# A change to a kernel

A Trainium2 kernel in raw Bass. Each change is traced through the code before it is run; then its result is given, and at the end why.

## The inputs

From the reference program:

~~~python
kernel_name = 'mk_seq_postln_d1_jaxref_r8_8e675a'
~~~

The reference program's inputs, by name, type and shape:

~~~text
L0_attn_x: float32 [4, 512, 256]
L0_attn_Wq: float32 [256, 256]
L0_attn_bq: float32 [256]
L0_attn_Wk: float32 [256, 256]
L0_attn_bk: float32 [256]
L0_attn_Wv: float32 [256, 256]
L0_attn_bv: float32 [256]
L0_attn_Wo: float32 [256, 256]
L0_attn_bo: float32 [256]
L0_ffn_w_gate: float32 [256, 8]
L0_ffn_w_gate_up: float32 [8, 256, 256]
L0_ffn_w_down: float32 [8, 128, 256]
L0_ffn_w_sh_gate_up: float32 [256, 1024]
L0_ffn_w_sh_down: float32 [512, 256]
~~~

## The kernel

This version passes the check below. Parts that the changes do not touch are left out, as marked.

~~~python
from contextlib import ExitStack
import numpy as np
import concourse.bass as bass
from concourse import mybir
F32 = mybir.dt.float32
F32R = mybir.dt.float32r
BF16 = mybir.dt.bfloat16
I32 = mybir.dt.int32
U32 = mybir.dt.uint32
ALU = mybir.AluOpType
ACT = mybir.ActivationFunctionType
AX = mybir.AxisListType
P = 128
NB, SEQ, D = 4, 512, 256
KD = D // P
NH, DH = 16, 16
HB = P // DH
NE, TOPK, IM, IS = 8, 2, 128, 512
CS = IS // P
TB = SEQ // P
T = NB * TB
TOK = NB * SEQ
NT = -(-((TOK * TOPK + NE * (P - 1)) // P) // 4) * 4
REG = TOK + P
SPARE = NE * REG
EPS_ATT, EPS_LN = 1e-6, 1e-5
AW = KD * 2 * D + KD * D + KD * D
WKV, WQ, WO = 0, KD * 2 * D, KD * 2 * D + KD * D
SH_GU = 0
SH_DN = SH_GU + KD * 2 * IS
EX = SH_DN + CS * D
EX_W = KD * 2 * IM + D
FW = EX + NE * EX_W
CHUNK = 512
NCH = FW // CHUNK
TAG = 2
HEAT = 12
DT = D + TAG
UNIT = 2
EARLY_B = 2
AHEAD = 2
RING = 4
WORD_TILES = 8
WORDS = NT // WORD_TILES
NTW = NT + RING
E_BITS = (NE - 1).bit_length()
C_ID, C_BLK = 0, P
C_HEAD = C_BLK + P
C_DEC = C_HEAD + HB
C_EPS = C_DEC + TB
C_IOTA = C_EPS + TB
C_TRI = C_IOTA + NE
C_TILE = C_TRI + P
C_TOK = C_TILE + NTW
C_FILL = C_TOK + T
NC_ = C_FILL + TAG
def build(nc, xT, x, watt, batt, bq, wffn, wgate, consts, out):
    x_scat = nc.dram_tensor("x_slots", [SPARE + P, DT], F32).ap()
    y_scat = nc.dram_tensor("y_pairs", [2 * TOK, D], F32).ap()
    ctx = ExitStack()
    with ctx:
        def sb(name, shape, dt=F32):
            return ctx.enter_context(nc.sbuf_tensor(name, shape, dt))
        def sem(name):
            return ctx.enter_context(nc.semaphore(name))
        cst = sb("cst", [P, NC_])
        tri = sb("tri", [P, P], BF16)
        ones = sb("ones", [P, P], BF16)
        heat = sb("heat", [P, 512], BF16)
        one_f = sb("one_f", [P, P], F32R)
        b_row = sb("b_row", [P, 3 * D], F32R)
# ... lines 72 to 103 left out
        top_i = sb("top_i", [P, T, 8], U32)
        ix_f = sb("ix_f", [P, T, TOPK])
        hot = sb("hot", [P, TOPK, T * NE])
        hot_m = sb("hot_m", [P, T * NE], BF16)
        pos = sb("pos", [P, T * NE])
        slot_f = sb("slot_f", [P, TOPK, T])
        slot = sb("slot", [P, TOPK, T], U32)
        w_top = sb("w_top", [P, TOPK, T])
        wtmp = sb("wtmp", [P, 3, T])
        base = sb("base", [P, NB + 1, NE])
        pad_row = sb("pad_row", [P, NE], I32)
        row_f = sb("row_f", [P, 2, NTW])
        row_i = sb("row_i", [P, NTW], I32)
        cnt = sb("cnt", [P, 6, NE])
        cnt_i = sb("cnt_i", [P, 2, NE], I32)
        te_c, te_n = (k_sb[:, 2 * n:2 * n + 2, :].rearrange("p a d -> p (a d)")[:, 0:NTW * NE].rearrange(
            "p (t e) -> p t e", e=NE) for n in range(2))
        te_f = sb("te_f", [P, NTW])
        dst = sb("dst", [P, NT], U32)
        te_w = sb("te_w", [1, WORDS])
        te_i = sb("te_i", [1, WORDS], I32)
        b_raw = k_sb[:, 0:3, :].rearrange("p a d -> p (a d)")
        fill = sb("fill", [P, DT])
        diag = stage[:, :, :].rearrange("p a (t n) -> p (a t) n", n=P).rearrange("p (t j) n -> p t j n", j=TOPK)
        sg, hf = xt_raw[:, 0], xt_raw[:, 1]
        hh_hi = xt_hi[:, :, :, :].rearrange("p a k n -> p (a k) n")
        hh_lo = xt_lo[:, :, :, :].rearrange("p a k n -> p (a k) n")
        def hh(b):
            if b % 2 == 0:
                return hh_hi, hh_lo
            return tuple(w[:, :].rearrange("p (c n) -> p c n", c=CS) for w in (wa_hi, wa_lo))
        xg = o_sb
        ey = x1_t[:, :, :].rearrange("p k (a n) -> p (k a) n", a=2)
# ... lines 137 to 139 left out
        def xe_bank(u):
            return bank[(4, 7, 6, 3)[u]][:, 0:KD * P]
        eg = q_t[:, 0, 0:2 * IM].rearrange("p (a n) -> p a n", a=2)
        eh = q_t[:, 1, 0:2 * IM].rearrange("p (a n) -> p a n", a=2)
        def homes(o):
            return o.rearrange("p (n i j d) -> p n i j d", n=1, i=UNIT, j=TOPK, d=D)
        free = [homes(k_sb[:, :, :].rearrange("p t d -> p (t d)")),
                homes(v_sb[:, :, :, :].rearrange("p t k n -> p (t k n)")[:, 0:TB * D]),
                homes(x1_t[:, :, :].rearrange("p k n -> p (k n)")),
                homes(q_t[:, :, :].rearrange("p k n -> p (k n)")),
                homes(o_sb[:, :, :].rearrange("p t d -> p (t d)")[:, 0:TB * D])]
        n_pair = len(free)
        pair = [free[n % n_pair][:, 0] for n in range(T // UNIT)]
        ident = cst[:, C_ID:C_ID + P]
        blk = cst[:, C_BLK:C_BLK + P]
        headm = cst[:, C_HEAD:C_HEAD + HB]
        bank = [ctx.enter_context(nc.psum_tensor(f"bank{i}", [P, 512], F32)) for i in range(8)]
        lg_bank = bank[7][:, 0:TB * NE]
        h_bank, y_bank = bank[2], bank[5]
        def last_sum(t):
            return bank[(4, 7, 0, 1)[t]][:, 0:D]
        first_bank = [bank[n] for n in (0, 1, 4, 5)]
        def x1t_bank(b, m):
            return bank[(4, 6)[m]] if b == NB - 1 else bank[2 + m]
        names = """
            heat_ready b_cleared ones_ready bf_ready bias_in bias_ready cst_in small_in
# ... lines 166 to 178 left out
        S = {n: sem(n) for n in names}
        xg_in = [sem(f"xg_in{u}") for u in range(RING)]
        ey_st = [sem(f"ey_st{u}") for u in range(RING)]
        pair_in = [sem(f"pair_in{n}") for n in range(T // UNIT)]
        xt_in = [S["xt_in0"], S["xt_in1"]]
        stage_in = [S["stage_in0"], S["stage_in1"]]
        def rstd(g, link, h):
            va, y, m = nw[:, h, 0, :], nw[:, h, 1, :], nw[:, h, 3, :]
            link(g.tensor_scalar(va, mv[:, h, :, 1], EPS_LN, None, ALU.add),
                 g.tensor_scalar(m, mv[:, h, :, 0], -1.0, None, ALU.mult))
            link(g.tensor_tensor(y, va, power[:, h, :], ALU.pow))
            return g.tensor_tensor(m, m, y, ALU.mult)
        block = ctx.enter_context(nc.Block())
        @block.sync
        def _(sp):
            def load_xt(b):
                sp.dma_start(xt_raw[:, b % 2], xT[b].rearrange("p (k n) -> p k n", k=KD)).then_inc(xt_in[b % 2], 16)
            def load_res(b):
                sp.dma_start(x1[:, b * TB:(b + 1) * TB, 0:D], x[b].rearrange("(t p) d -> p t d", p=P)
                             ).then_inc(S[f"res_in{b}"], 16)
# ... lines 199 to 209 left out
            def load_chunk(i):
                if i >= 2:
                    sp.wait_ge(S["wf_split"], 2 * (i - 1))
                sp.dma_start(stage[:, i % 2, :], wffn[:, i * CHUNK:(i + 1) * CHUNK]).then_inc(stage_in[i % 2], 16)
# ... lines 214 to 223 left out
                    b = 2 if i == 2 else 3
                    sp.wait_ge(S["xhi_ready"], b - 1)
                    if b == 2:
                        sp.wait_ge(S["xlo_first"], 1)
                    else:
                        sp.wait_ge(S["xlo_ready"], 1)
                    sp.wait_ge(S["kv_mm"], TB)
                    load_xt(b)
                load_chunk(i)
            sp.wait_ge(S["pads_out"], 1)
            for e in range(NE):
                pad = sp.value_load(pad_row[0:1, e:e + 1], min_val=0, max_val=SPARE - P)
                sp.dma_start(x_scat[bass.ds(pad, P), :], fill[:, :]).then_inc(S["pads_in"], 16)
            for b in range(NB):
                sp.wait_ge(S[f"scattered{b}"], 16 * TOPK * TB)
            sp.wait_ge(S["pads_in"], 16 * NE)
            sp.wait_ge(S["spare_in"], 16)
            sp.wait_ge(S["rows_out"], 1)
            def load_tile(j, u):
                if j >= RING:
                    sp.wait_ge(S["xe_lo_out"], j - RING + 1)
                row = sp.value_load(row_i[0:1, RING - 1 + j:RING + j], min_val=0, max_val=SPARE)
                sp.dma_start(xg[:, u, :], x_scat[bass.ds(row, P), :]).then_inc(xg_in[u], 16)
            for j in range(NT):
                load_tile(j, j % RING)
            for u in range(RING):
                sp.wait_ge(ey_st[u], 16 * (NT // RING))
            for n in range(T // UNIT):
                if n >= n_pair:
                    sp.wait_ge(S["acc_out"], UNIT * (n - n_pair + 1))
                rows = slice(2 * n * UNIT * P, 2 * (n + 1) * UNIT * P)
                sp.dma_start(pair[n].rearrange("p i j d -> p i (j d)"),
                             y_scat[rows, :].rearrange("(i p j) d -> p i (j d)", p=P, j=TOPK)).then_inc(pair_in[n], 16)
            def store(b, t, tiles):
                sp.dma_start(out[b].rearrange("(t p) d -> p t d", p=P)[:, t:t + tiles, :],
                             x1[:, b * TB + t:b * TB + t + tiles, 0:D]).then_inc(S["stored"], 16)
            for b in range(NB - 1):
                for t in (0, 2):
                    sp.wait_ge(S["fin_out"], b * TB + t + 2)
                    store(b, t, 2)
            for t, tiles in ((0, 2), (2, 1), (3, 1)):
                sp.wait_ge(S["fin_last_out"], t + tiles)
                store(NB - 1, t, tiles)
            sp.wait_ge(S["stored"], 16 * (2 * NB + 1))
        @block.tensor
        def _(pe):
            mm = nc.tensor.matmul
            def split3(o, w_hi, w_lo, m_hi, m_lo, start, stop, **more):
                mm(o, w_hi, m_hi, start=start, stop=False, **more)
                mm(o, w_hi, m_lo, start=False, stop=False, **more)
                return mm(o, w_lo, m_hi, start=False, stop=stop, **more)
            def proj_kv(b, t):
                i = b * TB + t
# ... lines 277 to 302 left out
            def k_t_v(b):
                pe.wait_ge(S["kv_out"], TB * (b + 1))
                if b >= 1:
                    pe.wait_ge(S["ot_hi_out"], KD * (b - 1) + 1)
                    pe.wait_ge(S["ot_lo_out"], KD * (b - 1) + 1)
                for m in range(KD):
                    o = bank[4][:, m * (P + 1):(m + 1) * (P + 1)]
                    for t in range(TB):
                        last = mm(o, k_sb[:, t, m * P:(m + 1) * P], v_sb[:, t, m, :],
                                  start=(t == 0), stop=(t == TB - 1))
                last.then_inc(S["kvp_mm"], 1)
# ... lines 314 to 339 left out
            def proj_o(b):
                def home(t):
                    return bank[5 + t % 2][:, 0:D]
                def bias(t):
                    mm(home(t), one_f[:, :], b_row[:, 2 * D:3 * D], start=True, stop=False)
                def product(t, k):
                    c = slice(t * P, (t + 1) * P)
                    w = slice(WO + k * D, WO + (k + 1) * D)
                    return split3(home(t), ot_hi[:, k, c], ot_lo[:, k, c], wa_hi[:, w], wa_lo[:, w], False, k == KD - 1)
                bias(0)
                bias(1)
# ... lines 351 to 364 left out
            def x1_transposed(b):
                pe.wait_ge(S["x1_out"], TB * (b + 1))
                if b < NB - 2:
                    pe.wait_ge(S["q_out"], KD * (b + 3))
                for t in range(TB):
                    for m in range(KD):
                        last = nc.tensor.transpose(x1t_bank(b, m)[:, t * P:(t + 1) * P],
                                                   x1[:, b * TB + t, m * P:(m + 1) * P], ident)
                last.then_inc(S["x1t_mm"], 1)
            def router(b):
                pe.wait_ge(S["x1f_out"], KD * (b + 1))
                pe.wait_ge(S["ot_lo_out"], KD * min(b + 2, NB))
                if b >= 1:
                    pe.wait_ge(S["lg_out"], b)
                for t in range(TB):
                    for k in range(KD):
                        last = mm(lg_bank[:, t * NE:(t + 1) * NE], x1_t[:, k, t * P:(t + 1) * P], wg_sb[:, k, :],
                                  start=(k == 0), stop=(k == KD - 1))
                last.then_inc(S["lg_mm"], 1)
            def ranks(b):
                pe.wait_ge(S["hot_out"], b + 1)
                if b == 0:
                    pe.wait_ge(S["bf_ready"], 1)
                if b >= 2:
                    pe.wait_ge(S["r_out"], T)
                    pe.wait_ge(S["base_out"], b)
                o = bank[4 if b < 2 else 5][:, 0:(TB + 1) * NE]
                h = hot_m[:, b * TB * NE:(b + 1) * TB * NE]
                mm(o[:, 0:TB * NE], tri[:, :], h, start=True, stop=False, skip_group_check=True)
                for s in range(1, TB + 1):
                    last = mm(o[:, s * NE:], ones[:, :], h[:, 0:(TB + 1 - s) * NE], start=False, stop=(s == TB),
                              skip_group_check=True)
                last.then_inc(S["rank_mm"], 1)
            def shared_gu(b, c, part=None, ks=range(KD)):
                i = b * CS + c
                if c == 0:
                    pe.wait_ge(S["x1hi_out"], KD * (b + 1))
                    pe.wait_ge(S["x1lo_out"], KD * (b + 1))
                if i >= 2:
                    pe.wait_ge(S["sh_out"], i - 1)
                for g in range(2) if part is None else (part,):
                    o = bank[2 * (i % 2) + g][:, :]
                    for k in ks:
                        w = slice(SH_GU + k * 2 * IS + g * IS + c * P, SH_GU + k * 2 * IS + g * IS + (c + 1) * P)
                        last = split3(o, wf_hi[:, w], wf_lo[:, w], x1t_hi[:, b, k, :], x1t_lo[:, b, k, :],
                                      k == 0, k == KD - 1)
                if part != 0 and ks[-1] == KD - 1:
                    last.then_inc(S["sgu_mm"], 1)
            words = []
            def experts_word():
                q = len(words)
                words.append(pe.value_load(te_i[0:1, q:q + 1], min_val=0, max_val=(1 << (E_BITS * WORD_TILES)) - 1))
            def expert_of(j):
                return pe.snap((words[j // WORD_TILES] >> (E_BITS * (j % WORD_TILES))) & (NE - 1))
            def last_rows(t):
                i = T - TB + t
                o = last_sum(t)
                if t == 2:
                    pe.wait_ge(S["sh_out"], NB * CS - 1)
                pe.wait_ge(pair_in[i // UNIT], 16)
                for j in range(TOPK):
                    mm(o, diag[:, t, j, :], pair[i // UNIT][:, i % UNIT, j, :], start=(j == 0), stop=False)
                mm(o, ident, x1[:, i, 0:D], start=False, stop=False)
            def shared_dn(b, h):
                if h == 0:
                    pe.wait_ge(S["shh_out"], CS * (b + 1))
                    pe.wait_ge(S["shl_out"], CS * (b + 1))
                if b in (1, 2):
                    pe.wait_ge(S["sres_out"], 2 * (b - 1) + h + 1)
                m_hi, m_lo = hh(b)
                for t in (2 * h, 2 * h + 1):
                    o = last_sum(t) if b == NB - 1 else bank[5 + h][:, (t % 2) * D:(t % 2 + 1) * D]
                    for c in range(CS):
                        w = slice(SH_DN + c * D, SH_DN + (c + 1) * D)
                        n = slice(t * P, (t + 1) * P)
                        last = split3(o, m_hi[:, c, n], m_lo[:, c, n], wf_hi[:, w], wf_lo[:, w],
                                      c == 0 and b < NB - 1, c == CS - 1)
                    if b == NB - 1 or t % 2:
                        last.then_inc(S["sdn_mm"], 1)
            def first_kv():
                def product(t, k):
                    mm(first_bank[t][:, :], xt_raw[:, 0, k, t * P:(t + 1) * P],
                       wa_raw[:, WKV + k * 2 * D:WKV + (k + 1) * 2 * D], start=(k == 0), stop=False)
                def bias(t):
                    mm(first_bank[t][:, :], one_f[:, :], b_row[:, 0:2 * D], start=False, stop=True
                       ).then_inc(S["kv_mm"], 1)
# ... lines 451 to 475 left out
            for b in range(NB):
# ... lines 477 to 496 left out
                else:
                    pe.wait_ge(S["kv_out"], T)
                    pe.wait_ge(S["wf_split"], 2 * (EX // CHUNK))
                    shared_gu(0, 0, part=0)
                    attend(b, range(0, 2))
                    shared_gu(0, 0, part=1)
                    ranks(b - 2)
                    x1_transposed(b - 1)
                    attend(b, range(2, TB))
                    pe.wait_ge(S["x1f_out"], KD * (NB - 1))
                    shared_gu(0, 1, part=0)
                    o_transposed(b)
                    shared_gu(0, 1, part=1)
                    shared_gu(0, 2, part=0)
                    proj_o(b)
                if b >= 1:
                    router(b - 1)
            shared_gu(0, 2, part=1)
            shared_gu(0, 3)
            ranks(NB - 2)
            shared_gu(1, 0)
            x1_transposed(NB - 1)
            shared_gu(1, 1)
            router(NB - 1)
            shared_gu(1, 2)
            ranks(NB - 1)
            shared_gu(1, 3)
            pe.wait_ge(S["base_out"], NB)
            shared_dn(0, 0)
            shared_dn(0, 1)
            pe.wait_ge(S["te_out"], 1)
            shared_gu(2, 0, part=0)
            experts_word()
            shared_gu(2, 0, part=1)
            experts_word()
            shared_dn(1, 0)
            shared_dn(1, 1)
            def e_transposed(j, u, rounds):
                pe.wait_ge(xg_in[u], 16 * rounds)
                o = xe_bank(u)
                for k in range(KD):
                    last = nc.tensor.transpose(o[:, k * P:(k + 1) * P], xg[:, u, k * P:(k + 1) * P], ident)
                last.then_inc(S["xt_e_mm"], 1)
            ex_hi, ex_lo = (o[:, EX:].rearrange("p (e n) -> p e n", e=NE) for o in (wf_hi, wf_lo))
            def e_gate_up(j, u, e):
                pe.wait_ge(S["xe_lo_out"], j + 1)
                o = bank[u % 2][:, 0:2 * IM]
                for k in range(KD):
                    n = slice(k * 2 * IM, (k + 1) * 2 * IM)
                    last = split3(o, xe_hi[:, u, k, :], xe_lo[:, u, k, :], ex_hi[:, bass.ds(e, 1), n],
                                  ex_lo[:, bass.ds(e, 1), n], k == 0, k == KD - 1)
                last.then_inc(S["egu_mm"], 1)
            def e_h_transposed(j, u):
                pe.wait_ge(S["eh_out"], j + 1)
                if j >= 1:
                    pe.wait_ge(S["he_lo_out"], j)
                nc.tensor.transpose(h_bank[:, 0:P], eh[:, u % 2, :], ident).then_inc(S["eht_mm"], 1)
            def e_down(j, u, e, later=None):
                if j == NT - 1:
                    pe.wait_ge(S["he_lo_out"], NT)
                if j >= 1:
                    pe.wait_ge(S["ey_out"], j)
                w_hi, w_lo = (w[:, bass.ds(e, 1), KD * 2 * IM:] for w in (ex_hi, ex_lo))
                mm(y_bank[:, 0:D], he_hi[:, u % 2, :], w_hi, start=True, stop=False)
                mm(y_bank[:, 0:D], he_hi[:, u % 2, :], w_lo, start=False, stop=False)
                e = expert_of(later) if later is not None else None
                mm(y_bank[:, 0:D], he_lo[:, u % 2, :], w_hi, start=False, stop=True).then_inc(S["ey_mm"], 1)
                return e
            pe.wait_ge(S["wf_split"], 2 * NCH)
            expert = [expert_of(0), expert_of(1), expert_of(2)]
            shared_gu(2, 1, part=0, ks=[0])
            experts_word()
            shared_gu(2, 1, part=0, ks=[1])
            experts_word()
            e_transposed(0, 0, 1)
            e_transposed(1, 1, 1)
            shared_gu(2, 1, part=1, ks=[0])
            experts_word()
            shared_gu(2, 1, part=1, ks=[1])
            pe.wait_ge(S["sres_out"], EARLY_B * 2)
            e_transposed(2, 2, 1)
            e_gate_up(0, 0, expert[0])
            e_gate_up(1, 1, expert[1])
            pe.wait_ge(S["sh_out"], EARLY_B * CS + AHEAD)
            e_transposed(3, 3, 1)
            e_h_transposed(0, 0)
            e_transposed(4, 0, 2)
            e_gate_up(2, 2, expert[2])
            e_h_transposed(1, 1)
            expert.append(e_down(0, 0, expert[0], 3))
            for s in range(2, NT + 1):
                if s + 3 < NT:
                    e_transposed(s + 3, (s + 3) % RING, (s + 3) // RING + 1)
                if s + 1 < NT:
                    e_gate_up(s + 1, (s + 1) % RING, expert[s + 1])
                if s >= NT - 1:
                    shared_gu(2, AHEAD, part=0, ks=[s - (NT - 1)])
                if s < NT:
                    e_h_transposed(s, s % RING)
                expert.append(e_down(s - 1, (s - 1) % RING, expert[s - 1], s + 2 if s + 2 < NT else None))
            shared_gu(2, AHEAD, part=1)
            pe.wait_ge(S["he_lo_out"], NT)
            for c in range(AHEAD + 1, CS):
                shared_gu(2, c)
            shared_gu(3, 0)
            pe.wait_ge(S["ey_out"], NT)
            shared_dn(2, 0)
            shared_dn(2, 1)
            for c in range(1, CS):
                shared_gu(3, c)
            pe.wait_ge(S["diag_out"], TB * TOPK)
            for t in range(TB):
                last_rows(t)
            shared_dn(3, 0)
            shared_dn(3, 1)
        @block.scalar
        def _(act):
            copy, activation = nc.scalar.copy, nc.scalar.activation
            HS = SEQ // 2
            def load_half(h, into):
                act.dma_start(xt_raw[:, 0, :, h * HS:(h + 1) * HS],
                              xT[0].rearrange("p (k n) -> p k n", k=KD)[:, :, h * HS:(h + 1) * HS]).then_inc(into, 16)
            load_half(0, S["xt_half_in"])
            act.wait_ge(S["b_cleared"], 3)
            act.dma_start(b_raw[0:1, :], batt).then_inc(S["bias_in"], 16)
            act.dma_start(b_raw[32:33, :], batt).then_inc(S["bias_in"], 16)
            load_half(1, xt_in[0])
            activation(warm[:, 1:2], warm[:, 0:1], ACT.Silu)
            def split_x_hi(b):
                act.wait_ge(xt_in[b % 2], 16 * (b // 2 + 1))
                if b >= 2:
                    act.wait_ge(S["q_mm"], KD * (b - 1))
                for k in range(KD):
                    last = copy(xt_hi[:, b % 2, k, :], xt_raw[:, b % 2, k, :])
                last.then_inc(S["xhi_ready"], 1)
            def kv_out(b, t):
                act.wait_ge(S["kv_mm"], b * TB + t + 1)
                if b >= 1 and t == 0:
                    act.wait_ge(S["kvp_mm"], b)
                o = first_bank[t] if b == 0 else bank[t % 2]
                activation(k_sb[:, t, :], o[:, 0:D], ACT.Relu, scale=cst[:, C_DEC + t:C_DEC + t + 1])
                copy(v_sb[:, t, :, 0:P], o[:, D:2 * D].rearrange("p (k n) -> p k n", k=KD)).then_inc(S["kv_out"], 1)
            def q_out(b, ms=range(KD)):
                for m in ms:
                    act.wait_ge(S["q_mm"], KD * b + m + 1)
                    if b >= 1:
                        act.wait_ge(S["num_mm"], TB * b)
                    activation(q_t[:, m, :], bank[2 + m][:, :], ACT.Relu, bias=bq_sb[:, m:m + 1]).then_inc(S["q_out"], 1)
            def ot_hi_out(b):
                if b >= 1:
                    act.wait_ge(S["y_mm"], TB * b)
                for m in range(KD):
                    act.wait_ge(S["ot_mm"], KD * b + m + 1)
                    copy(ot_hi[:, m, :], bank[(4, 7)[m]][:, :]).then_inc(S["ot_hi_out"], 1)
            def x1_apply(b):
                if b == NB - 1:
                    act.wait_ge(S["nw_last_out"], 1)
                else:
                    act.wait_ge(S["nw_out"], b + 1)
                for t in range(TB):
                    r = x1[:, b * TB + t, 0:D]
                    activation(r, r, ACT.Identity, scale=nw[:, b, 1, t:t + 1], bias=nw[:, b, 3, t:t + 1]
                               ).then_inc(S["x1_out"], 1)
            def x1f_out(b):
                act.wait_ge(S["x1t_mm"], b + 1)
                if b >= 1:
                    act.wait_ge(S["lg_mm"], b)
                    act.wait_ge(S["x1lo_out"], KD * b)
                for m in range(KD):
                    copy(x1_t[:, m, :], x1t_bank(b, m)[:, :]).then_inc(S["x1f_out"], 1)
                act.wait_ge(S["x1f_out"], KD * (b + 1))
                for m in range(KD):
                    copy(x1t_hi[:, b, m, :], x1_t[:, m, :]).then_inc(S["x1hi_out"], 1)
            def shared_sg(b, c):
                i = b * CS + c
                act.wait_ge(S["sgu_mm"], i + 1)
                if i >= 2:
                    act.wait_ge(S["sh_out"], i - 1)
                activation(sg[:, i % 2, :], bank[2 * (i % 2)][:, :], ACT.Silu).then_inc(S["sg_out"], 1)
            def shared_hh(b, c):
                i = b * CS + c
                act.wait_ge(S["sh_out"], i + 1)
                if c == 0 and b == 1:
                    act.wait_ge(S["y_mm"], T)
                if c == 0 and b >= 2:
                    act.wait_ge(S["sdn_mm"], 2 * (b - 1))
                copy(hh(b)[0][:, c, :], hf[:, i % 2, :]).then_inc(S["shh_out"], 1)
# ... lines 684 to 731 left out
            act.wait_ge(S["gap_out"], 1)
            activation(wtmp[:, 1, :], wtmp[:, 0, :], ACT.Exp).then_inc(S["exp_out"], 1)
            activation(warm[:, 1:2], warm[:, 0:1], ACT.Silu)
            shared_sg(2, 0)
            shared_hh(2, 0)
            def e_x_hi(j, u):
                act.wait_ge(S["xt_e_mm"], j + 1)
                copy(xe_hi[:, u, :, :], xe_bank(u).rearrange("p (k n) -> p k n", k=KD)
                     ).then_inc(S["xe_hi_out"], 1)
            def e_silu(j, u):
                act.wait_ge(S["egu_mm"], j + 1)
                activation(eg[:, u % 2, :], bank[u % 2][:, 0:IM], ACT.Silu).then_inc(S["eg_out"], 1)
            def e_h_hi(j, u):
                act.wait_ge(S["eht_mm"], j + 1)
                copy(he_hi[:, u % 2, :], h_bank[:, 0:P]).then_inc(S["he_hi_out"], 1)
            def e_y(j, u, rounds):
                act.wait_ge(S["ey_mm"], j + 1)
                if rounds is not None:
                    act.wait_ge(ey_st[u], 16 * rounds)
                copy(ey[:, u, :], y_bank[:, 0:D]).then_inc(S["ey_out"], 1)
            act.wait_ge(S["y_mm"], T)
            act.wait_ge(S["lg_mm"], NB)
            act.wait_ge(S["num_mm"], T)
            e_x_hi(0, 0)
            e_x_hi(1, 1)
            shared_sg(2, 1)
            e_x_hi(2, 2)
            e_silu(0, 0)
            shared_hh(2, 1)
            e_silu(1, 1)
            e_x_hi(3, 3)
            e_h_hi(0, 0)
            e_x_hi(4, 0)
            e_silu(2, 2)
            e_h_hi(1, 1)
            act.wait_ge(S["x1lo_out"], KD * NB)
            e_y(0, 0, None)
            for s in range(2, 2 + RING - 1):
                e_x_hi(s + 3, (s + 3) % RING)
                e_silu(s + 1, (s + 1) % RING)
                e_h_hi(s, s % RING)
                e_y(s - 1, s - 1, None)
            with act.Fori(0, NT // RING - 2) as i:
                for v in range(RING):
                    s = i * RING + (v + RING + 1)
                    e_x_hi(s + 3, v)
                    e_silu(s + 1, (v + 2) % RING)
                    e_h_hi(s, (v + 1) % RING)
                    e_y(s - 1, v, i + 1)
            for s in range(NT - 3, NT + 1):
                if s + 1 < NT:
                    e_silu(s + 1, (s + 1) % RING)
                if s < NT:
                    e_h_hi(s, s % RING)
                e_y(s - 1, (s - 1) % RING, (s - 1) // RING)
            def apply_norm(b, t):
                if b < EARLY_B:
                    act.wait_ge(S["ln_out"], b + 1)
                else:
                    act.wait_ge(S["mean_out"], 1)
                r = x1[:, b * TB + t, 0:D]
                activation(r, r, ACT.Identity, scale=nw[:, b, 1, t:t + 1], bias=nw[:, b, 3, t:t + 1]
                           ).then_inc(S["fin_out"], 1)
            for b, c in [(2, c) for c in range(AHEAD, CS)] + [(3, c) for c in range(CS)]:
                shared_sg(b, c)
                shared_hh(b, c)
            def root(b, ts):
                act.wait_ge(S["bn_out"], b * TB + ts.stop)
                activation(nw[:, b, 0, ts], mv[:, b, ts, 1], ACT.Sqrt, bias=eps_ln[:, 0:1]).then_inc(S["std_out"], 1)
            activation(warm[:, 1:2], warm[:, 0:1], ACT.Sqrt)
            for b in range(EARLY_B):
                for t in range(TB):
                    apply_norm(b, t)
            root(2, slice(0, TB))
            root(3, slice(0, 2))
            apply_norm(2, 0)
# ... lines 808 to 813 left out
        def _(dve):
            v = nc.vector
            chain = [0]
            def link(*instructions):
                for ins in instructions:
                    chain[0] += 1
                    ins.then_inc(S["dve_chain"], 1)
                dve.wait_ge(S["dve_chain"], chain[0])
            def split_w(at, n):
                raw = wa_raw[:, at:at + n]
                link(v.tensor_copy(wa_hi[:, at:at + n], raw))
                return v.tensor_tensor(wa_lo[:, at:at + n], raw, wa_hi[:, at:at + n].bitcast(F32), ALU.subtract)
            v.memset(heat[:, :], 0.0).then_inc(S["heat_ready"], 1)
            v.memset(warm[:, :], 0.0).then_inc(S["b_cleared"], 1)
# ... lines 828 to 834 left out
            def split_first_x_lo(h, made, done):
                dve.wait_ge(made, 1)
                n = slice(h * SEQ // 2, (h + 1) * SEQ // 2)
                v.tensor_tensor(xt_lo[:, 0, :, n], xt_raw[:, 0, :, n], xt_hi[:, 0, :, n].bitcast(F32), ALU.subtract
                                ).then_inc(done, 1)
# ... lines 840 to 857 left out
            v.memset(cnt[:, 1, :], 1.0)
            link(v.tensor_scalar(base[:, 0, :], cst[:, C_IOTA:C_IOTA + NE], float(REG), None, ALU.mult))
            def kvm_out(b):
                dve.wait_ge(S["kvp_mm"], b + 1)
                if b >= 1:
                    dve.wait_ge(S["num_mm"], TB * b)
                o = bank[4][:, 0:KD * (P + 1)].rearrange("p (m n) -> p m n", m=KD)
                v.tensor_tensor(kvm[:, :, 0:P], o[:, :, 0:P], blk.unsqueeze(1).broadcast_to([P, KD, P]), ALU.mult)
                v.tensor_tensor(kvm[:, :, P:P + HB], o[:, :, P:P + 1].broadcast_to([P, KD, HB]),
                                headm.unsqueeze(1).broadcast_to([P, KD, HB]), ALU.mult).then_inc(S["kvm_out"], 1)
            def o_out(b, t):
                dve.wait_ge(S["num_mm"], TB * b + t + 1)
                o = bank[5 + t % 2][:, 0:KD * (P + HB)].rearrange("p (k n) -> p k n", k=KD)
                zt = z[:, t % 2]
                link(v.tensor_scalar(zt, o[:, :, P:P + HB], cst[:, C_EPS + t:C_EPS + t + 1], None, ALU.add))
                link(v.reciprocal(zt, zt))
                if t == 0 and b >= 1:
                    dve.wait_ge(S["ot_mm"], KD * b)
                v.tensor_tensor(o_sb[:, t, 0:D].rearrange("p (k h e) -> p k h e", k=KD, h=HB),
                                o[:, :, 0:P].rearrange("p k (h e) -> p k h e", h=HB),
                                zt.unsqueeze(3).broadcast_to([P, KD, HB, DH]), ALU.mult).then_inc(S["o_out"], 1)
            def ot_lo_out(b):
                if b >= 1:
                    dve.wait_ge(S["y_mm"], TB * b)
                for m in range(KD):
                    dve.wait_ge(S["ot_hi_out"], KD * b + m + 1)
                    v.tensor_tensor(ot_lo[:, m, :], bank[(4, 7)[m]][:, :], ot_hi[:, m, :].bitcast(F32),
                                    ALU.subtract).then_inc(S["ot_lo_out"], 1)
            def moments(b):
                dve.wait_ge(S[f"res_in{b}"], 16)
                def stats(t):
                    dve.wait_ge(S["r_out"], TB * b + t + 1)
                    v.bn_stats(stat[:, t, :], x1[:, b * TB + t, 0:D]).then_inc(S["st_out"], 1)
# ... lines 891 to 900 left out
            def top_two(b):
# ... lines 902 to 909 left out
                link(last)
                link(v.tensor_copy(ix_f[:, ts, :], top_i[:, ts, 0:TOPK]))
                es = slice(b * TB * NE, (b + 1) * TB * NE)
                iota = cst[:, C_IOTA:C_IOTA + NE].unsqueeze(1).broadcast_to([P, TB, NE])
                for j in range(TOPK):
                    last = v.tensor_tensor(hot[:, j, es].rearrange("p (t e) -> p t e", t=TB), iota,
                                           ix_f[:, ts, j:j + 1].broadcast_to([P, TB, NE]), ALU.is_equal)
# ... lines 917 to 920 left out
            def shared_h(b, c):
                i = b * CS + c
                dve.wait_ge(S["sg_out"], i + 1)
                if i >= 2:
                    dve.wait_ge(S["shh_out"], i - 1)
                    dve.wait_ge(S["shl_out"], i - 1)
                v.tensor_tensor(hf[:, i % 2, :], bank[2 * (i % 2) + 1][:, :], sg[:, i % 2, :], ALU.mult
                                ).then_inc(S["sh_out"], 1)
            def shared_lo(b, c):
                i = b * CS + c
                dve.wait_ge(S["shh_out"], i + 1)
                m_hi, m_lo = hh(b)
                v.tensor_tensor(m_lo[:, c, :], hf[:, i % 2, :], m_hi[:, c, :].bitcast(F32), ALU.subtract
                                ).then_inc(S["shl_out"], 1)
            def shared_out(b, h):
                dve.wait_ge(S["sdn_mm"], 2 * b + h + 1)
                r = x1[:, b * TB + 2 * h:b * TB + 2 * h + 2, 0:D]
                if h == 0:
                    dve.wait_ge(S[f"scattered{b}"], 16 * TOPK * TB)
                v.tensor_tensor(r, bank[5 + h][:, :].rearrange("p (i d) -> p i d", i=2), r, ALU.add
                                ).then_inc(S["sres_out"], 1)
            def gap():
                v.tensor_tensor(wtmp[:, 0, :], top_v[:, :, 1], top_v[:, :, 0], ALU.subtract).then_inc(S["gap_out"], 1)
            def slots(b):
# ... lines 945 to 952 left out
                dve.wait_ge(S["base_out"], b + 1)
                link(v.tensor_tensor(hot[:, :, es], hot[:, :, es], pos[:, es].unsqueeze(1).broadcast_to([P, TOPK, TB * NE]),
                                     ALU.mult))
                link(v.tensor_reduce(slot_f[:, :, ts], hot[:, :, es].rearrange("p j (t e) -> p j t e", e=NE), AX.X, ALU.add))
                v.tensor_copy(slot[:, :, ts], slot_f[:, :, ts]).then_inc(S["slots_out"], 1)
            def tile_experts():
                c, ct = cnt, cnt_i
                v.tensor_copy(pad_row[:, :], base[:, NB, :]).then_inc(S["pads_out"], 1)
                link(v.tensor_tensor(c[:, 5, :], base[:, NB, :], base[:, 0, :], ALU.subtract))
                link(v.tensor_scalar(ct[:, 0, :], c[:, 5, :], float(P - 1), None, ALU.add))
                link(v.tensor_scalar(ct[:, 1, :], ct[:, 0, :], P.bit_length() - 1, None, ALU.logical_shift_right))
                link(v.tensor_copy(c[:, 0, :], ct[:, 1, :]))
                link(v.tensor_tensor_scan(c[:, 2, :], c[:, 1, :], c[:, 0, :], 0.0, ALU.mult, ALU.add))
                nth = cst[:, C_TILE:C_TILE + NTW]
                link(v.tensor_tensor(te_c[:, :, :], c[:, 2, :].unsqueeze(1).broadcast_to([P, NTW, NE]),
                                     nth.unsqueeze(2).broadcast_to([P, NTW, NE]), ALU.is_le))
                link(v.tensor_tensor(te_n[:, :, :], te_c[:, :, :], c[:, 0, :].unsqueeze(1).broadcast_to([P, NTW, NE]),
                                     ALU.mult),
                     v.tensor_reduce(te_f[:, :], te_c[:, :, :], AX.X, ALU.add))
                link(v.tensor_reduce(row_f[:, 0, :], te_n[:, :, :], AX.X, ALU.add))
                link(v.tensor_tensor(row_f[:, 0, :], nth, row_f[:, 0, :], ALU.subtract),
                     v.tensor_scalar(row_f[:, 1, :], te_f[:, :], float(REG), None, ALU.mult))
                link(v.scalar_tensor_tensor(row_f[:, 0, :], row_f[:, 0, :], float(P), row_f[:, 1, :], ALU.mult, ALU.add),
                     v.tensor_scalar(te_f[:, :], te_f[:, :], float(NE - 1), None, ALU.min))
                v.tensor_scalar(row_i[:, :], row_f[:, 0, :], float(SPARE), None, ALU.min).then_inc(S["rows_out"], 1)
                def column(n):
                    return te_f[0:1, RING - 1:RING - 1 + NT].rearrange("p (q w) -> p q w", w=WORD_TILES)[:, :, n]
                link(v.tensor_copy(te_w[:, :], column(WORD_TILES - 1)))
                for n in reversed(range(WORD_TILES - 1)):
                    word = te_w if n else te_i
                    ins = v.scalar_tensor_tensor(word[:, :], te_w[:, :], float(1 << E_BITS), column(n), ALU.mult, ALU.add)
                    if n:
                        link(ins)
                ins.then_inc(S["te_out"], 1)
            def weights():
                dve.wait_ge(S["exp_out"], 1)
                link(v.tensor_scalar(wtmp[:, 2, :], wtmp[:, 1, :], 1.0, None, ALU.add))
                link(v.reciprocal(w_top[:, 0, :], wtmp[:, 2, :]))
                v.tensor_tensor(w_top[:, 1, :], wtmp[:, 1, :], w_top[:, 0, :], ALU.mult).then_inc(S["wtop_out"], 1)
                dve.wait_ge(S["wtop_out"], 1)
            def e_x_lo(j, u):
                dve.wait_ge(S["xe_hi_out"], j + 1)
                v.scalar_tensor_tensor(dst[:, bass.ds(j, 1)], xg[:, u, D + 1:DT], te_f[:, bass.ds(j + (RING - 1), 1)],
                                       xg[:, u, D:D + 1], ALU.not_equal, ALU.add).then_inc(S["dst_out"], 1)
                v.tensor_tensor(xe_lo[:, u, :, :], xe_bank(u).rearrange("p (k n) -> p k n", k=KD),
                                xe_hi[:, u, :, :].bitcast(F32), ALU.subtract).then_inc(S["xe_lo_out"], 1)
            def e_h(j, u):
                dve.wait_ge(S["eg_out"], j + 1)
                v.tensor_tensor(eh[:, u % 2, :], bank[u % 2][:, IM:2 * IM], eg[:, u % 2, :], ALU.mult
                                ).then_inc(S["eh_out"], 1)
            def e_h_lo(j, u):
                dve.wait_ge(S["he_hi_out"], j + 1)
                v.tensor_tensor(he_lo[:, u % 2, :], h_bank[:, 0:P], he_hi[:, u % 2, :].bitcast(F32),
                                ALU.subtract).then_inc(S["he_lo_out"], 1)
            for b in range(NB - 1):
# ... lines 1008 to 1010 left out
                for t in range(TB):
                    o_out(b, t)
                    if b >= 2 and t == 2:
                        slots(b - 2)
                ot_lo_out(b)
# ... lines 1016 to 1040 left out
            shared_h(1, 1)
            top_two(b)
            shared_lo(1, 1)
            shared_h(1, 2)
            slots(b)
            gap()
            shared_lo(1, 2)
            tile_experts()
            shared_h(1, 3)
            shared_lo(1, 3)
            shared_out(0, 0)
            shared_out(0, 1)
            weights()
            shared_h(2, 0)
            shared_lo(2, 0)
            shared_out(1, 0)
            dve.wait_ge(S["wf_split"], 2 * NCH)
            for t in range(TB):
                for j in range(TOPK):
                    i = T - TB + t
                    v.tensor_scalar(diag[:, t, j, :], ident, w_top[:, j, i:i + 1], None, ALU.mult
                                    ).then_inc(S["diag_out"], 1)
            shared_out(1, 1)
            e_x_lo(0, 0)
            e_x_lo(1, 1)
            shared_h(2, 1)
            e_x_lo(2, 2)
            e_h(0, 0)
            shared_lo(2, 1)
            e_h(1, 1)
            e_x_lo(3, 3)
            e_h_lo(0, 0)
            e_x_lo(4, 0)
            e_h(2, 2)
            e_h_lo(1, 1)
            with dve.Fori(0, NT // RING - 2) as i:
                for w in range(RING):
                    s = i * RING + (w + 2)
                    e_x_lo(s + 3, (w + 1) % RING)
                    e_h(s + 1, (w + 3) % RING)
                    e_h_lo(s, (w + 2) % RING)
            for s in range(NT - RING - 2, NT):
                if s + 3 < NT:
                    e_x_lo(s + 3, (s + 3) % RING)
                if s + 1 < NT:
                    e_h(s + 1, (s + 1) % RING)
                e_h_lo(s, s % RING)
            def combine(n):
                dve.wait_ge(pair_in[n], 16)
                dve.wait_ge(S["sres_out"], n + 1)
                for j in reversed(range(TOPK)):
                    for i in range(n * UNIT, (n + 1) * UNIT):
                        r = x1[:, i, 0:D]
                        ins = v.scalar_tensor_tensor(r, pair[n][:, i % UNIT, j, :], w_top[:, j, i:i + 1], r,
                                                     ALU.mult, ALU.add)
                        if j == 0:
                            ins.then_inc(S["acc_out"], 1)
                    if j:
                        link(ins)
            def last_moments(b, ts):
                for t in ts:
                    r = x1[:, b * TB + t, 0:D]
                    if b < NB - 1:
                        dve.wait_ge(S["acc_out"], b * TB + t + 1)
                    else:
                        dve.wait_ge(S["sdn_mm"], 2 * b + t + 1)
                        r = last_sum(t)
                    last = v.bn_stats(stat_end[:, b, t, :], r)
                link(last)
                for t in ts:
                    v.bn_aggr(mv[:, b, t, :], stat_end[:, b, t, :]).then_inc(S["bn_out"], 1)
            def inverse(b, ts, roots):
                dve.wait_ge(S["std_out"], roots)
                link(v.reciprocal(nw[:, b, 1, ts], nw[:, b, 0, ts]))
            def apply_norm(b, t):
                v.tensor_scalar(x1[:, b * TB + t, 0:D], last_sum(t), mv[:, b, t, 0:1], nw[:, b, 1, t:t + 1],
                                ALU.subtract, ALU.mult).then_inc(S["fin_last_out"], 1)
            def h_and_lo(b, c):
                shared_h(b, c)
                shared_lo(b, c)
            for c in range(AHEAD, CS):
                h_and_lo(2, c)
            h_and_lo(3, 0)
# ... lines 1124 to 1154 left out
        def _(pool):
# ... lines 1156 to 1163 left out
            def link(*instructions):
                for ins in instructions:
                    chain[0] += 1
                    ins.then_inc(S["pool_chain"], 1)
                pool.wait_ge(S["pool_chain"], chain[0])
            def x1_norm(b):
                pool.wait_ge(S["mom_out"], TB * (b + 1))
                rstd(g, link, slice(b, b + 1)).then_inc(S["nw_last_out" if b == NB - 1 else "nw_out"], 1)
            def split_x_lo(b):
                pool.wait_ge(S["xhi_ready"], b + 1)
                for k in range(KD):
                    last = g.tensor_tensor(xt_lo[:, b % 2, k, :], xt_raw[:, b % 2, k, :],
                                           xt_hi[:, b % 2, k, :].bitcast(F32), ALU.subtract)
                last.then_inc(S["xlo_ready"], 1)
            def split_chunk(i):
                pool.wait_ge(stage_in[i % 2], 16 * (i // 2 + 1))
                c = slice(i * CHUNK, (i + 1) * CHUNK)
                g.tensor_copy(wf_hi[:, c], stage[:, i % 2, :]).then_inc(S["wf_split"], 1)
                pool.wait_ge(S["wf_split"], 2 * i + 1)
                g.tensor_tensor(wf_lo[:, c], stage[:, i % 2, :], wf_hi[:, c].bitcast(F32), ALU.subtract
                                ).then_inc(S["wf_split"], 1)
            def x1_lo(b):
                pool.wait_ge(S["x1hi_out"], KD * (b + 1))
                for m in range(KD):
                    g.tensor_tensor(x1t_lo[:, b, m, :], x1_t[:, m, :], x1t_hi[:, b, m, :].bitcast(F32),
                                    ALU.subtract).then_inc(S["x1lo_out"], 1)
            def scatter(b, part):
                if part == 0:
                    pool.wait_ge(S["slots_out"], b + 1)
                    pool.wait_ge(S["tags_out"], 2 * (b + 1))
                    pool.wait_ge(S["x1_out"], TB * (b + 1))
                half = TB // 2
                first = b * TB + part * half
                for t in range(first, first + half):
                    for j in range(TOPK):
                        pool.indirect_dma_start(out=x_scat,
                                                out_offset=bass.IndirectOffsetOnAxis(ap=slot[:, j, t:t + 1], axis=0),
                                                in_=x1[:, t, :], in_offset=None).then_inc(S[f"scattered{b}"], 16)
            split_x_lo(1)
            for i in range(0, 4):
# ... lines 1204 to 1230 left out
            def send(j, u):
                pool.wait_ge(S["ey_out"], j + 1)
                pool.wait_ge(S["dst_out"], j + 1)
                pool.indirect_dma_start(out=y_scat, out_offset=bass.IndirectOffsetOnAxis(ap=dst[:, j:j + 1], axis=0),
                                        in_=ey[:, u, :], in_offset=None,
                                        bounds_check=2 * TOK - 1, oob_is_err=False).then_inc(ey_st[u], 16)
            for j in range(NT):
                send(j, j % RING)
            for b in range(EARLY_B):
                pool.wait_ge(S["bn_out"], (b + 1) * TB)
                rstd(g, link, slice(b, b + 1)).then_inc(S["ln_out"], 1)
def constants():
    p = np.arange(P)
    c = np.zeros((P, NC_), np.float32)
    c[:, C_ID:C_ID + P] = np.eye(P)
    c[:, C_BLK:C_BLK + P] = p[:, None] // DH == p[None, :] // DH
    c[:, C_HEAD:C_HEAD + HB] = p[:, None] // DH == np.arange(HB)[None, :]
    decay = np.exp(-(np.arange(TB)[None, :] * P + p[:, None]).astype(np.float32) / np.float32(SEQ))
    c[:, C_DEC:C_DEC + TB] = decay
    c[:, C_EPS:C_EPS + TB] = np.float32(EPS_ATT) / decay
    c[:, C_IOTA:C_IOTA + NE] = np.arange(NE)
    c[:, C_TRI:C_TRI + P] = p[:, None] < p[None, :]
    c[:, C_TILE:C_TILE + NTW] = np.arange(NTW) - (RING - 1)
    c[:, C_TOK:C_TOK + T] = 2 * (np.arange(T)[None, :] * P + p[:, None])
    c[:, C_FILL:C_FILL + TAG] = np.stack([2 * (TOK + p), -np.ones(P)], axis=1)
    return c
def rows(w):
    return w.reshape(-1, P, w.shape[-1]).transpose(1, 0, 2).reshape(P, -1)
def kernel(**inputs):
    import concourse.bacc as bacc
    from concourse.bass_utils import run_bass_kernel_spmd
    a = {n.replace("L0_", ""): np.asarray(v) for n, v in inputs.items()}
# ... lines 1263 to 1265 left out
    arrays = {
        "xT": np.stack([rows(x[b].T) for b in range(NB)]),
        "x": x,
        "watt": np.concatenate([rows(wkv), rows(a["attn_Wq"].T), rows(a["attn_Wo"].T)], axis=1),
        "batt": np.concatenate([a["attn_bk"], a["attn_bv"], a["attn_bo"]])[None, :],
        "bq": rows(a["attn_bq"][:, None]),
        "wffn": np.concatenate([rows(a["ffn_w_sh_gate_up"]), rows(a["ffn_w_sh_down"])]
                               + [rows(w[e]) for e in range(NE) for w in (gu, dn)], axis=1),
# ... lines 1274 to 1278 left out
    aps = [nc.dram_tensor(f"in_{n}", v.shape, mybir.dt.from_np(v.dtype), kind="ExternalInput").ap()
           for n, v in arrays.items()]
    out = nc.dram_tensor("out_0", [NB, SEQ, D], F32, kind="ExternalOutput").ap()
    build(nc, *aps, out)
    r = run_bass_kernel_spmd(nc, [{f"in_{n}": v for n, v in arrays.items()}], core_ids=[0])
    return r.results[0]["out_0"]
~~~

## The check

Each version is built for the chip and then run in the instruction-level simulator with its race detector on. The run must end, and the outputs must be finite and agree with the reference within bounds. A version can fail by a data race, a semaphore race, a deadlock, NaN or inf, wrong values, a read of memory that it has not written, or a refusal by the build. The simulator fills memory that was never written with NaN and refuses most reads of bytes that still belong to an earlier tile. The race detector takes semaphore waits and drains, with what follows from them, as order. Queue order serves between TensorE's matmuls and transposes, except in the row-tile case below; on another engine it does not order a compute instruction's write after an earlier compute instruction's read, whatever the distance. It also counts as data races, when nothing orders them, two engines on one PSUM bank and 32-partition quadrant, reads included; two matmuls from different row tiles of one tiling mode into one bank and quadrant; and two Pool instructions in which different Q7 cores both read or both write the same 16 partitions, the cores being counted from each operand's start partition. A wait on an engine's compute instruction covers its earlier compute instructions. Most reads of SBUF or PSUM bytes last written under another tensor's name are refused, padding included.

## Change 1, to the kernel above

~~~diff
--- before.py
+++ after.py
@@ -20,7 +20,7 @@
 TB = SEQ // P
 T = NB * TB
 TOK = NB * SEQ
-NT = -(-((TOK * TOPK + NE * (P - 1)) // P) // 4) * 4
+NT = (TOK * TOPK + NE * (P - 1)) // P
 REG = TOK + P
 SPARE = NE * REG
 EPS_ATT, EPS_LN = 1e-6, 1e-5
@@ -41,8 +41,9 @@
 AHEAD = 2
 RING = 4
 WORD_TILES = 8
-WORDS = NT // WORD_TILES
-NTW = NT + RING
+WORDS = -(-NT // WORD_TILES)
+NTW = WORDS * WORD_TILES + RING
+LOOPS = (NT - RING - 3) // RING
 E_BITS = (NE - 1).bit_length()
 C_ID, C_BLK = 0, P
 C_HEAD = C_BLK + P
@@ -247,7 +248,7 @@
             for j in range(NT):
                 load_tile(j, j % RING)
             for u in range(RING):
-                sp.wait_ge(ey_st[u], 16 * (NT // RING))
+                sp.wait_ge(ey_st[u], 16 * len(range(u, NT, RING)))
             for n in range(T // UNIT):
                 if n >= n_pair:
                     sp.wait_ge(S["acc_out"], UNIT * (n - n_pair + 1))
@@ -568,14 +569,14 @@
             experts_word()
             shared_gu(2, 1, part=0, ks=[1])
             experts_word()
-            e_transposed(0, 0, 1)
-            e_transposed(1, 1, 1)
             shared_gu(2, 1, part=1, ks=[0])
             experts_word()
+            e_transposed(0, 0, 1)
             shared_gu(2, 1, part=1, ks=[1])
+            e_transposed(1, 1, 1)
+            e_gate_up(0, 0, expert[0])
             pe.wait_ge(S["sres_out"], EARLY_B * 2)
             e_transposed(2, 2, 1)
-            e_gate_up(0, 0, expert[0])
             e_gate_up(1, 1, expert[1])
             pe.wait_ge(S["sh_out"], EARLY_B * CS + AHEAD)
             e_transposed(3, 3, 1)
@@ -755,8 +756,8 @@
             e_x_hi(0, 0)
             e_x_hi(1, 1)
             shared_sg(2, 1)
+            e_silu(0, 0)
             e_x_hi(2, 2)
-            e_silu(0, 0)
             shared_hh(2, 1)
             e_silu(1, 1)
             e_x_hi(3, 3)
@@ -771,14 +772,16 @@
                 e_silu(s + 1, (s + 1) % RING)
                 e_h_hi(s, s % RING)
                 e_y(s - 1, s - 1, None)
-            with act.Fori(0, NT // RING - 2) as i:
+            with act.Fori(0, LOOPS) as i:
                 for v in range(RING):
                     s = i * RING + (v + RING + 1)
                     e_x_hi(s + 3, v)
                     e_silu(s + 1, (v + 2) % RING)
                     e_h_hi(s, (v + 1) % RING)
                     e_y(s - 1, v, i + 1)
-            for s in range(NT - 3, NT + 1):
+            for s in range(RING + 1 + LOOPS * RING, NT + 1):
+                if s + 3 < NT:
+                    e_x_hi(s + 3, (s + 3) % RING)
                 if s + 1 < NT:
                     e_silu(s + 1, (s + 1) % RING)
                 if s < NT:
@@ -976,7 +979,7 @@
                      v.tensor_scalar(te_f[:, :], te_f[:, :], float(NE - 1), None, ALU.min))
                 v.tensor_scalar(row_i[:, :], row_f[:, 0, :], float(SPARE), None, ALU.min).then_inc(S["rows_out"], 1)
                 def column(n):
-                    return te_f[0:1, RING - 1:RING - 1 + NT].rearrange("p (q w) -> p q w", w=WORD_TILES)[:, :, n]
+                    return te_f[0:1, RING - 1:RING - 1 + WORDS * WORD_TILES].rearrange("p (q w) -> p q w", w=WORD_TILES)[:, :, n]
                 link(v.tensor_copy(te_w[:, :], column(WORD_TILES - 1)))
                 for n in reversed(range(WORD_TILES - 1)):
                     word = te_w if n else te_i
@@ -1064,8 +1067,8 @@
             e_x_lo(0, 0)
             e_x_lo(1, 1)
             shared_h(2, 1)
+            e_h(0, 0)
             e_x_lo(2, 2)
-            e_h(0, 0)
             shared_lo(2, 1)
             e_h(1, 1)
             e_x_lo(3, 3)
@@ -1073,13 +1076,13 @@
             e_x_lo(4, 0)
             e_h(2, 2)
             e_h_lo(1, 1)
-            with dve.Fori(0, NT // RING - 2) as i:
+            with dve.Fori(0, LOOPS) as i:
                 for w in range(RING):
                     s = i * RING + (w + 2)
                     e_x_lo(s + 3, (w + 1) % RING)
                     e_h(s + 1, (w + 3) % RING)
                     e_h_lo(s, (w + 2) % RING)
-            for s in range(NT - RING - 2, NT):
+            for s in range(2 + LOOPS * RING, NT):
                 if s + 3 < NT:
                     e_x_lo(s + 3, (s + 3) % RING)
                 if s + 1 < NT:
~~~

### Trace

1. Hunks in order.
 - `NT` loses its rounding to a multiple of 4. This touches `dst`, every `range(NT)` and every total semaphore count.
 - `WORDS`, `NTW` and the new `LOOPS` touch `te_w`, `te_i`, `te_f`, `row_f`, `row_i` and the constant columns.
 - The sync engine's final `ey_st[u]` wait becomes a count per slot.
 - The tensor engine moves `e_transposed(0)` and `e_transposed(1)` (banks 4, 7) later, and `e_gate_up(0)` (bank 0) ahead of the `sres_out` wait.
 - ACT puts `e_silu(0)` ahead of `e_x_hi(2)`. Its loop runs `LOOPS` trips, and its tail starts at `RING + 1 + LOOPS * RING` with a guarded `e_x_hi`.
 - `column(n)` slices `WORDS * WORD_TILES` entries.
 - DVE puts `e_h(0)` ahead of `e_x_lo(2)`. Its loop takes `LOOPS` and its tail starts at `2 + LOOPS * RING`.

2. Constants. TOK = 4*512 = 2048. TOK*TOPK = 4096 and NE*(P-1) = 1016, so the sum is 5112. 128*39 = 4992 and 128*40 = 5120, so NT = 39, where it was 40. WORDS = ceil(39/8) = 5, as before. NTW = 40+4 = 44, as before. LOOPS = (39-4-3)//4 = 32//4 = 8. The old trip count was 40//4-2 = 8.

3. Are 39 tiles enough? The sum of ceil(n_e/128) with total 4096 is at most floor(5112/128) = 39. No token tile is lost.

4. Shapes. `te_f` has 44 columns, and `column` slices 3:43, which is 40 entries viewed as 5 by 8. `te_c` takes 44*8 = 352 of the 512 elements of its two k_sb rows. `dst[:, j:j+1]` is used for j up to 38 in `send`, inside 39 columns. `expert_of(38)` uses word 4, and `experts_word()` is called 2+2+1 = 5 times. The sizes hold.

5. `ey_st` at the end. Slots 0, 1 and 2 get 10 sends each, and slot 3 gets j = 3, 7, ..., 35, which is 9. `len(range(3, 39, 4))` = 9, so the wait is 144 and is met exactly by those 9 sends, provided they all happen.

6. Does the early `e_gate_up(0, 0)` collide in bank 0? The previous user of bank 0 is `shared_gu(2, 0)` (i = 8), read by `shared_sg(2, 0)` on ACT. `e_gate_up(0)` waits `xe_lo_out` >= 1. That comes from DVE's `e_x_lo(0)`, which waits `xe_hi_out` >= 1, an ACT copy issued after `shared_sg(2, 0)`. The chain covers the read. `shared_gu(2, 1)` uses banks 2 and 3. Bank 1 is written by `e_gate_up(1)` after `xe_lo_out` >= 2, which is behind DVE's `shared_h(2, 0)`. Bank 6 is written by `e_transposed(2)` still after `sres_out` >= 4. No conflict appears.

7. Can the reordered start lock up? The tensor engine completes `e_transposed(0)`, part 1 of `shared_gu(2, 1)`, then `e_transposed(1)`, and waits `xe_lo_out` >= 1. ACT's `e_x_hi(0)` needs `xt_e_mm` >= 1, and DVE's `e_x_lo(0)` follows it. DVE's `shared_out(1, 1)` needs `sdn_mm` 4, issued before. Then `e_silu(0)` needs `egu_mm` 1, `e_h(0)` needs `eg_out` 1, and `e_x_hi(2)` needs the third transpose. The tensor engine issues that one after `sres_out` 4, without needing `e_h(0)`. The start runs.

8. DVE loop. `s = i * RING + (w + 2)`: the first trip gives s = 2..5 and e_x_lo(5..8). Trip 4 gives s = 18..21 and e_x_lo(21..24). The last trip (i = 7) gives s = 30..33 and e_x_lo up to 36. That is below 39. The tail starts at 34: `e_x_lo(37)`, `e_x_lo(38)`, then the guard stops it. DVE's counts match 39 tiles.

9. ACT loop. The prologue covers s = 2..4 with `e_x_hi` 5, 6, 7. In the loop `s = i * RING + (v + RING + 1)`. The first trip gives s = 5..8 and `e_x_hi` 8..11. Trip i = 4 gives s = 21..24 and `e_x_hi` 24..27. The last trip, i = 7, gives s = 33, 34, 35, 36 and `e_x_hi` 36, 37, 38, 39. The call inside the loop has no guard. Is tile 39 real? With NT = 39 the last tile is 38, so `e_x_hi(39, 3)` is one too many.

10. Is the loop's end exclusive, so that trip 7 is the last and is really run? The old tail was `range(NT - 3, NT + 1)`, which is 37..40, right after a loop of 8 trips ending at s = 36. The new tail starts at 5+32 = 37 as well. Eight trips are confirmed by both, so i = 7, v = 3 executes.

11. What does that call wait for? `act.wait_ge(S["xt_e_mm"], j + 1)` with j = 39 asks for 40. Increments come from `last.then_inc(S["xt_e_mm"], 1)` in `e_transposed`. That function is called for j = 0..4 by hand and then under `if s + 3 < NT:` for s = 2..35, which is j = 5..38. The total is 5+34 = 39. No other printed line increments it, so the value 40 is never reached.

12. Who depends on ACT past that point? At s = 36 the stuck `e_x_hi(39, 3)` stands before `e_silu(37)`, `e_h_hi(36)` and `e_y(35)`. The tensor engine reaches s = 36: `e_gate_up(37)`, then `e_h_transposed(36)`, and then `e_down(35)`, whose `ey_out` >= 35 is met by `e_y(34)`. At s = 37, `e_h_transposed(37)` waits `eh_out` >= 38, which DVE's `e_h(37)` gives only after `eg_out` >= 38 from `e_silu(37)`. DVE stops there too. Pool's `send(35)` waits `ey_out` >= 36. The sync engine waits on `ey_st`. Nothing can issue a further transpose.

13. Remaining place: the ACT tail's `e_x_hi` guard at s = 37 tests 40 < 39, so it never fires. The tail was meant to take over `e_x_hi` after the loop, but with LOOPS = 8 the loop has already overshot. The bound inside the loop needs 4*LOOPS+7 <= 38, and 8 gives 39.

14. Weighing. The moved gate-up and the sizes close on their waits and counts. The overshoot in ACT's last trip is certain on every schedule, with data playing no part. No refusal by the build or earlier race shows in the printed lines. The forecast is a hang at ACT's wait for `xt_e_mm` >= 40, with the outputs never stored.

Verdict before the run: it deadlocks (chance of passing: 3 in 100).

### Result

The version deadlocked.

~~~text
DeadlockException: Deadlock detected!
simulate(): machine quiescent with 13 timeline(s) still parked — deadlock:
  The program has branches, so an instruction said to be still to come may never run.
  Core 0: ACT is stuck at I-4100 (TensorCopy, kernel.py:740): xt_e_mm (Sem180) is 39 and must be >= 40. Everything found on this core that adds to it has run; PE I-3408 (Matmult, kernel.py:539) is the last in program order.
  Core 0: SP is stuck at I-813 (EventSemaphore, just before kernel.py:256): ey_st0 (Sem206) is 144 and must be >= 160. PL I-5425 (DMACopy, kernel.py:1237) would add 16, but comes 5 instructions after I-5417, where PL is stuck.
  Core 0: DVE is stuck at I-4841 (TensorTensor, kernel.py
~~~

## Trying a fix

Steps 9, 11 and 13 found it: `xt_e_mm` 39 against 40 is the eighth trip's `e_x_hi(39, 3)`. Behind it, odd `NT` lets `shared_gu(2, AHEAD, part=0)` at s = 38 overwrite tile 38's bank 0 before `e_h_transposed(38)` waits for `eh_out` 39.

~~~diff
--- before.py
+++ after.py
@@ -44,5 +44,5 @@
 WORDS = -(-NT // WORD_TILES)
 NTW = WORDS * WORD_TILES + RING
-LOOPS = (NT - RING - 3) // RING
+LOOPS = (NT - 2 * RING) // RING
 E_BITS = (NE - 1).bit_length()
 C_ID, C_BLK = 0, P
@@ -591,8 +591,8 @@
                 if s + 1 < NT:
                     e_gate_up(s + 1, (s + 1) % RING, expert[s + 1])
+                if s < NT:
+                    e_h_transposed(s, s % RING)
                 if s >= NT - 1:
                     shared_gu(2, AHEAD, part=0, ks=[s - (NT - 1)])
-                if s < NT:
-                    e_h_transposed(s, s % RING)
                 expert.append(e_down(s - 1, (s - 1) % RING, expert[s - 1], s + 2 if s + 2 < NT else None))
             shared_gu(2, AHEAD, part=1)
~~~

`LOOPS` becomes 7: ACT's loop ends at `e_x_hi(35)`, its tail starts at s = 33 and takes tiles 36 to 38; DVE's tail starts at s = 30. The counts close at 39. With the swap, `eh_out` 39 precedes the shared product's write to bank 0, so both readers of tile 38 have finished. The remaining risk is a dependence on an even `NT` in left-out lines. Chance of passing: 90 in 100.

The patched version passed the check.

The run confirms that the patched version ends and passes; it was not run on a chip. The trip count cures the hang and keeps the 39 tiles. The swap was not run alone, so its race is argued, not shown. At s = 38 it gives up the shared product as work ahead of the `eh_out` 39 wait. For the race, an `eh_out` wait for `NT` before that product would also do. For the hang, shortening ACT's loop alone, with the start of its tail, would also do, since DVE's eighth trip reached only tile 36; that would leave the race open.

## Why change 1 failed

The deciding rule is arithmetic in the code: a wait must not exceed all the increments that can come. Before the change, `NT` was a multiple of `RING`, so the last trip of ACT's unguarded loop ended exactly at tile `NT - 1`. A chip would hang too, as an unsatisfiable semaphore wait; the Trainium skill's page "Debugging Trainium Hangs" lists that cause.

The trace in hindsight. The forecast was right. Steps 9 to 11 decided it and hold. The result settles the trip count of step 10 and the blockage of step 12.

The trace missed a second fault, hidden by the hang: at the odd count, the last tile and the first part of `shared_gu(2, AHEAD, ...)` meet in bank 0. With 40 tiles the last tile was in bank 1, and tile 38's reads had been waited for one step earlier. The patched version closes this by order; no run showed the fault itself.

To carry over. When a tile count stops being a multiple of the ring, compute the highest index that each unguarded loop body reaches and compare its wait with the producer's total. Then recheck the parity of the bank that the last tile leaves in use.
